# Moving the low-rank projection's PSUM output from the shared bank ring to the odd groups' sum bank

A Trainium2 kernel in raw Bass, reviewed for correctness before it was run.

## The reference

~~~python
import numpy as np
import jax
import jax.numpy as jnp
def _softmax(x, axis=-1):
    return jax.nn.softmax(x, axis=axis)
def _gelu(x):
    return jax.nn.gelu(x, approximate=True)
def _silu(x):
    return jax.nn.silu(x)
def _sigmoid(x):
    return jax.nn.sigmoid(x)
def _layernorm(x, axis=-1, eps=1e-05):
    m = jnp.mean(x, axis=axis, keepdims=True)
    v = jnp.var(x, axis=axis, keepdims=True)
    return (x - m) / jnp.sqrt(v + eps)
def _scatter_add(tgt, idx, src, axis=0):
    return tgt.at[idx].add(src)
def _segment_sum(src, seg, n):
    return jax.ops.segment_sum(src, seg, n)
kernel_name = 'mk_pixart_resid_d1_seqx_r4_c5c29e'
def setup_inputs(seed: int=0):
    np.random.seed(seed)
    _w = jnp.asarray
    def _rec_inputs():
        import jax
        import jax.numpy as jnp
        _rk = jax.random.key(seed)
        x = -0.0002928 + 1 * jax.random.normal(jax.random.fold_in(_rk, 1), (8, 256, 512), jnp.float32)
        _lenS = 256 - jax.random.randint(jax.random.fold_in(_rk, 7), (8,), 0, max(1, 256 // 4) + 1, jnp.int32)
        _lenS2 = 256 - jax.random.randint(jax.random.fold_in(_rk, 8), (8,), 0, max(1, 256 // 4) + 1, jnp.int32)
        _ctx_2048P = jax.random.normal(jax.random.fold_in(_rk, 11), (8, 16, 512), jnp.float32)
        _ctx_2048c = jax.random.dirichlet(jax.random.fold_in(_rk, 511), 0.3 * jnp.ones((16,), jnp.float32), (8, 256))
        _ctx_2048t = jnp.einsum('bsk,bkd->bsd', _ctx_2048c, _ctx_2048P)
        _ctx_2048t = _ctx_2048t * jax.lax.rsqrt(jnp.mean(jnp.square(_ctx_2048t)) + 1e-12) * 0.953939
        ctx_2048 = -1.39393e-06 + 0.999914 * (_ctx_2048t + 0.3 * jax.random.normal(jax.random.fold_in(_rk, 611), (8, 256, 512), jnp.float32))
        itok_B_779_1933 = jax.random.randint(jax.random.fold_in(_rk, 12), (8,), 779, 1934, jnp.int32)
        return (x, ctx_2048, itok_B_779_1933)
    x, ctx_2048, itok_B_779_1933 = _rec_inputs()
    def _L0_xcond_setup():
        import jax, jax.numpy as jnp
        import numpy as np
        NUM_HEADS = 8
        HEAD_DIM = 64
        AVG_K_LENGTH = 20
        SCALE = 1.0 / (HEAD_DIM ** 0.5 * float(np.log(AVG_K_LENGTH)))
        key = jax.random.key(seed)
        k1, k2, k3, k4 = jax.random.split(key, 4)
        B, HD, LQ, LK = (4, NUM_HEADS * HEAD_DIM, 512, 512)
        q = jax.random.normal(k1, (B, HD, LQ), dtype=jnp.float32)
        k = jax.random.normal(k2, (B, HD, LK), dtype=jnp.float32)
        v = jax.random.normal(k3, (B, HD, LK), dtype=jnp.float32)
        k_length = jax.random.randint(k4, (B,), 128, LK + 1, dtype=jnp.int32)
        return {'q': q, 'k': k, 'v': v, 'k_length': k_length}
    _L0_xcond_all = _L0_xcond_setup()
    _L0_xcond_in = {k: v for k, v in _L0_xcond_all.items() if k in ()}
    del _L0_xcond_all
    def _L0_ffn_setup():
        import jax, jax.numpy as jnp
        import numpy as np
        from jax import lax
        DIM = 512
        E = 8
        K = 2
        RANK = 32
        CAP_FACTOR = 1.25
        def gelu(x):
            return jax.nn.gelu(x, approximate=False)
        def _moe_forward(x, gate_w, w1, b1, w2, b2, wd, wu, sw1, sb1, sw2, sb2, swd, swu):
            B, S, D = x.shape
            T = B * S
            cap = max(1, int(T * CAP_FACTOR / E))
            xt = x.reshape(T, D)
            logits = xt @ gate_w
            probs_full = jax.nn.softmax(logits, axis=-1)
            top_p, top_i = lax.top_k(probs_full, K)
            out = jnp.zeros_like(xt)
            for k in range(K):
                e = top_i[:, k]
                w = top_p[:, k]
                onehot = jax.nn.one_hot(e, E, dtype=jnp.int32)
                pos_all = jnp.cumsum(onehot, axis=0) - 1
                pos = jnp.take_along_axis(pos_all, e[:, None], axis=1)[:, 0]
                keep = pos < cap
                pos_c = jnp.where(keep, pos, cap)
                buf = jnp.zeros((E, cap, D), x.dtype).at[e, pos_c].set(xt * keep[:, None].astype(x.dtype), mode='drop')
                h = gelu(jnp.einsum('ecd,edf->ecf', buf, w1) + b1[:, None, :])
                y = jnp.einsum('ecf,efd->ecd', h, w2) + b2[:, None, :]
                a = jnp.einsum('ecr,erd->ecd', gelu(jnp.einsum('ecd,edr->ecr', buf, wd)), wu)
                y = y + a
                tok = y[e, jnp.minimum(pos_c, cap - 1)]
                out = out + tok * keep[:, None].astype(x.dtype) * w[:, None]
            sh = gelu(xt @ sw1 + sb1) @ sw2 + sb2
            sh = sh + gelu(xt @ swd) @ swu
            out = out + 0.2 * sh
            return out.reshape(B, S, D)
        key = jax.random.key(seed)
        ks = jax.random.split(key, 16)
        s = 0.02
        d, h = (DIM, 4 * DIM)
        inp = {'x': jax.random.normal(ks[0], (4, 512, d), dtype=jnp.float32), 'gate_w': jax.random.normal(ks[1], (d, E), dtype=jnp.float32) * s, 'w1': jax.random.normal(ks[2], (E, d, h), dtype=jnp.float32) * s, 'b1': jnp.zeros((E, h), dtype=jnp.float32), 'w2': jax.random.normal(ks[3], (E, h, d), dtype=jnp.float32) * s, 'b2': jnp.zeros((E, d), dtype=jnp.float32), 'wd': jax.random.normal(ks[4], (E, d, RANK), dtype=jnp.float32) * s, 'wu': jax.random.normal(ks[5], (E, RANK, d), dtype=jnp.float32) * s, 'sw1': jax.random.normal(ks[6], (d, h), dtype=jnp.float32) * s, 'sb1': jnp.zeros((h,), dtype=jnp.float32), 'sw2': jax.random.normal(ks[7], (h, d), dtype=jnp.float32) * s, 'sb2': jnp.zeros((d,), dtype=jnp.float32), 'swd': jax.random.normal(ks[8], (d, RANK), dtype=jnp.float32) * s, 'swu': jax.random.normal(ks[9], (RANK, d), dtype=jnp.float32) * s}
        return inp
    _L0_ffn_all = _L0_ffn_setup()
    _L0_ffn_in = {k: v for k, v in _L0_ffn_all.items() if k in ('gate_w', 'w1', 'b1', 'w2', 'b2', 'wd', 'wu', 'sw1', 'sb1', 'sw2', 'sb2', 'swd', 'swu')}
    del _L0_ffn_all
    return {'x': x, 'ctx_2048': ctx_2048, 'itok_B_779_1933': itok_B_779_1933, 'L0_ffn_gate_w': _L0_ffn_in['gate_w'], 'L0_ffn_w1': _L0_ffn_in['w1'], 'L0_ffn_b1': _L0_ffn_in['b1'], 'L0_ffn_w2': _L0_ffn_in['w2'], 'L0_ffn_b2': _L0_ffn_in['b2'], 'L0_ffn_wd': _L0_ffn_in['wd'], 'L0_ffn_wu': _L0_ffn_in['wu'], 'L0_ffn_sw1': _L0_ffn_in['sw1'], 'L0_ffn_sb1': _L0_ffn_in['sb1'], 'L0_ffn_sw2': _L0_ffn_in['sw2'], 'L0_ffn_sb2': _L0_ffn_in['sb2'], 'L0_ffn_swd': _L0_ffn_in['swd'], 'L0_ffn_swu': _L0_ffn_in['swu']}
def reference(x, ctx_2048, itok_B_779_1933, L0_ffn_gate_w, L0_ffn_w1, L0_ffn_b1, L0_ffn_w2, L0_ffn_b2, L0_ffn_wd, L0_ffn_wu, L0_ffn_sw1, L0_ffn_sb1, L0_ffn_sw2, L0_ffn_sb2, L0_ffn_swd, L0_ffn_swu):
    import jax
    import jax.numpy as jnp
    def _L0_xcond_ref(q, k, v, k_length):
        import jax, jax.numpy as jnp
        import numpy as np
        NUM_HEADS = 8
        HEAD_DIM = 64
        AVG_K_LENGTH = 20
        SCALE = 1.0 / (HEAD_DIM ** 0.5 * float(np.log(AVG_K_LENGTH)))
        b, hd, lq = q.shape
        lk = k.shape[-1]
        d = hd // NUM_HEADS
        qh = q.reshape(b, NUM_HEADS, d, lq)
        kh = k.reshape(b, NUM_HEADS, d, lk)
        vh = v.reshape(b, NUM_HEADS, d, lk)
        s = SCALE * jnp.log(k_length.astype(jnp.float32))[:, None, None, None]
        attn = jnp.einsum('bhdq,bhdk->bhqk', qh, kh)
        attn = jax.nn.softmax(s * attn, axis=-1)
        out = jnp.einsum('bhqk,bhdk->bhdq', attn, vh)
        return out.reshape(b, hd, lq)
    def _L0_ffn_ref(x, gate_w, w1, b1, w2, b2, wd, wu, sw1, sb1, sw2, sb2, swd, swu):
        import jax, jax.numpy as jnp
        import numpy as np
        from jax import lax
        DIM = 512
        E = 8
        K = 2
        RANK = 32
        CAP_FACTOR = 1.25
        def gelu(x):
            return jax.nn.gelu(x, approximate=False)
        def _moe_forward(x, gate_w, w1, b1, w2, b2, wd, wu, sw1, sb1, sw2, sb2, swd, swu):
            B, S, D = x.shape
            T = B * S
            cap = max(1, int(T * CAP_FACTOR / E))
            xt = x.reshape(T, D)
            logits = xt @ gate_w
            probs_full = jax.nn.softmax(logits, axis=-1)
            top_p, top_i = lax.top_k(probs_full, K)
            out = jnp.zeros_like(xt)
            for k in range(K):
                e = top_i[:, k]
                w = top_p[:, k]
                onehot = jax.nn.one_hot(e, E, dtype=jnp.int32)
                pos_all = jnp.cumsum(onehot, axis=0) - 1
                pos = jnp.take_along_axis(pos_all, e[:, None], axis=1)[:, 0]
                keep = pos < cap
                pos_c = jnp.where(keep, pos, cap)
                buf = jnp.zeros((E, cap, D), x.dtype).at[e, pos_c].set(xt * keep[:, None].astype(x.dtype), mode='drop')
                h = gelu(jnp.einsum('ecd,edf->ecf', buf, w1) + b1[:, None, :])
                y = jnp.einsum('ecf,efd->ecd', h, w2) + b2[:, None, :]
                a = jnp.einsum('ecr,erd->ecd', gelu(jnp.einsum('ecd,edr->ecr', buf, wd)), wu)
                y = y + a
                tok = y[e, jnp.minimum(pos_c, cap - 1)]
                out = out + tok * keep[:, None].astype(x.dtype) * w[:, None]
            sh = gelu(xt @ sw1 + sb1) @ sw2 + sb2
            sh = sh + gelu(xt @ swd) @ swu
            out = out + 0.2 * sh
            return out.reshape(B, S, D)
        return _moe_forward(x, gate_w, w1, b1, w2, b2, wd, wu, sw1, sb1, sw2, sb2, swd, swu)
    x = x + _L0_xcond_ref(_layernorm(x, axis=-1), ctx_2048, ctx_2048, itok_B_779_1933)
    x = x + _L0_ffn_ref(_layernorm(x, axis=-1), L0_ffn_gate_w, L0_ffn_w1, L0_ffn_b1, L0_ffn_w2, L0_ffn_b2, L0_ffn_wd, L0_ffn_wu, L0_ffn_sw1, L0_ffn_sb1, L0_ffn_sw2, L0_ffn_sb2, L0_ffn_swd, L0_ffn_swu)
    return x
_drawn_inputs = setup_inputs
def setup_inputs(seed=0):
    import zlib
    import numpy as np
    out = dict(_drawn_inputs(seed))
    spreads = {'L0_ffn_b1': (0.0, 0.734),
     'L0_ffn_b2': (0.0, 0.387),
     'L0_ffn_sb1': (0.0, 0.8),
     'L0_ffn_sb2': (0.0, 0.545)}
    factors = {'L0_ffn_wd': 8.0, 'L0_ffn_wu': 8.0, 'L0_ffn_swd': 8.0, 'L0_ffn_swu': 8.0}
    for name, (base, spread) in spreads.items():
        noise = np.random.default_rng([zlib.crc32(name.encode()), seed]).standard_normal(out[name].shape)
        drawn = base * np.exp(spread * noise) if base else spread * noise
        out[name] = jnp.asarray(drawn.astype(out[name].dtype))
    for name, factor in factors.items():
        out[name] = (out[name] * factor).astype(out[name].dtype)
    return out
~~~

## The kernel before

This version passed the check below.

Parts that the change does not touch are left out, as marked.

~~~python
from contextlib import ExitStack
import concourse.bass as bass
from concourse import mybir
import itertools
import numpy as np
F32 = mybir.dt.float32
BF16 = mybir.dt.bfloat16
I32 = mybir.dt.int32
U16 = mybir.dt.uint16
ALU = mybir.AluOpType
ACT = mybir.ActivationFunctionType
X_AXIS = mybir.AxisListType.X
P = 128
B, C, L = 8, 256, 512
T, D = B * C, L
HEADS, HD = 8, 32
GROUPS = T // P
GH = P // HD
QT = L // P
UNITS = GH * QT
SCALE = 1.0 / (64 ** 0.5 * float(np.log(20)))
EPS = 1e-5
E, TOPK, RANK = 8, 2, 32
F = 4 * D
CAP = int(T * 1.25 / E)
SLOTS = TOPK * CAP
CH = SLOTS // P
KB, FB = D // P, F // P
PASS = 256
FIRST = [0, *range(1, GROUPS, PASS // P), GROUPS]
PASSES = len(FIRST) - 1
DROPPED = 1 << 14
STACK = 6
WIDE = RANK * 3
RANK_TILES = P // RANK
RANK_COLS = SLOTS // RANK_TILES
NX, NS = 4, 4
NPH = 8
NST = 3
WINDOWS = GROUPS // 2
SUMMED = [2, *range(4, GROUPS)]
EARLY = 8
LATE = 8
PREP = 3
AHEAD = 10
ONES = 3
PARTS = [0, 10, 14, GROUPS]
MOST = max(b - a for a, b in zip(PARTS, PARTS[1:]))
ROWS = T + SLOTS
TURNS = [(1, 2), (2, 2), (3, 12)]
# ... lines 51 to 57 left out
def work_order():
# ... lines 59 to 66 left out
    def value_step(g, t):
        for k in (1,) if g in SUMMED else range(2):
            add("values", g, t, k)
    def average(g):
# ... lines 71 to 113 left out
    def shared_up(p):
        add("rank", p)
        yield
        for fb in range(FB):
            add("up", p, fb)
            yield
    def shared_down(p, c):
        for fb in range(FB):
            add("down", p, c, fb)
            if fb == FB - 1:
                add("y", p, c)
# ... lines 125 to 149 left out
    def exponentials_and_down(w):
        downs = [shared_down(w - 1, c) for c in range(len(groups_of(w - 1)))]
        last = w == WINDOWS - 1
        for k, g in enumerate((2 * w, 2 * w + 1)):
# ... lines 154 to 163 left out
            for i in range(UNITS):
                if g in SUMMED and i % 2 and i > GH:
                    sums.append((g * UNITS + i, (g, i // GH, i % GH // 2)))
                add("exp", g, i)
# ... lines 168 to 182 left out
                if i >= (ONES if k else 5):
                    one_of(side, 1 if k == 0 and i < LATE else 2)
                if not k or not last:
                    one_of(first_part)
                if last and (k or not side):
                    if early:
                        one_of(early, 4)
# ... lines 190 to 192 left out
                one_of(downs, 2 if k == 0 and i < 2 else 1)
                if i % GH == 2 and (i > GH or k == 1):
                    value_step(*divmod(g * QT + i // GH - 1, QT))
                    if i < GH and g - 1 in SUMMED:
                        add("ones", g - 1)
            for _ in rows if k == 0 else ():
# ... lines 199 to 201 left out
    def up_pass(w):
# ... lines 203 to 216 left out
        for n, _ in enumerate(shared_up(w)):
# ... lines 218 to 222 left out
            if n == ONES - 1:
                value_step(b, QT - 1)
                if b in SUMMED:
                    add("ones", b)
            if w == 0 and n in (2, 3):
# ... lines 228 to 385 left out
    one_of(placed, 99)
    for _ in shared_up(PASSES - 1):
        one_of(routing, 5)
    one_of(routing, 99)
# ... lines 390 to 405 left out
    def last_downs():
        for p in range(PASSES - 2, PASSES):
            for c in range(len(groups_of(p))):
                yield from shared_down(p, c)
# ... lines 410 to 448 left out
def build(nc, x, ctx_in, itok, gate_w, w1, b1, w2, b2, wd, wu, sw1, sb1, sw2, sb2, swd, swu, out):
    stack = ExitStack()
    with stack:
        def sb(name, shape, dt):
            return stack.enter_context(nc.sbuf_tensor(name, shape, dt))
        def sem(name):
            return stack.enter_context(nc.semaphore(name))
# ... lines 456 to 459 left out
        parts_dram = nc.dram_tensor("split_parts", [2, 4, P, L], BF16, kind="Internal").ap()
        xn_rows = nc.dram_tensor("normed_rows", [ROWS, 2 * D], BF16, kind="Internal").ap()
        table = nc.dram_tensor("slot_table", [E * SLOTS, 2], I32, kind="Internal").ap()
# ... lines 463 to 512 left out
        QS, KS = zip(*[[at(f"{n}{i}", [P, GH, L], BF16, 2) for n in ("QS", "KS")] for i in range(NS)])
        VT = [at(f"VT{i}", [P, L], F32, 4) for i in range(2)]
# ... lines 515 to 524 left out
        MS = at("MS", [P, UNITS, HD], BF16, 2)
# ... lines 526 to 564 left out
        PB = stack.enter_context(nc.psum_tensor("banks", [P, 8, 512], F32))
# ... lines 566 to 580 left out
        s_parts, s_first_parts = sem("s_parts"), [sem(f"s_first_parts{i}") for i in range(2)]
        s_stack = [sem(f"s_stack{i}") for i in range(NS)]
        s_vt, s_vtc, s_vturn = sem("s_vt"), sem("s_vtc"), sem("s_vturn")
        s_score, s_max, s_ms, s_rows, s_row = (sem(n) for n in ("s_score", "s_max", "s_ms", "s_rows", "s_row"))
        s_st, s_exp = sem("s_st"), sem("s_exp")
        s_sum, s_ones = sem("s_sum"), sem("s_ones")
        s_pv, s_den, s_attn, s_out = (sem(n) for n in ("s_pv", "s_den", "s_attn", "s_out"))
        s_x1st = [sem(f"s_x1st{i}") for i in range(NX)]
        s_x2, s_x2r = sem("s_x2"), sem("s_x2r")
        s_x2st = [sem(f"s_x2st{i}") for i in range(2)]
        s_x2t, s_x2tc, s_gate, s_logit, s_xt = (sem(n) for n in ("s_x2t", "s_x2tc", "s_gate", "s_logit", "s_xt"))
        s_rank, s_low, s_up, s_gelu, s_rgelu = (sem(n) for n in ("s_rank", "s_low", "s_up", "s_gelu", "s_rgelu"))
        s_hha, s_hl = sem("s_hha"), sem("s_hl")
        s_down, s_y = sem("s_down"), sem("s_y")
        s_yst = [sem(f"s_yst{i}") for i in range(3)]
        s_last = sem("s_last")
        s_hstage = [sem(f"s_hstage{i}") for i in range(8)]
        s_stage = [sem(f"s_stage{i}") for i in range(NST)]
        s_whi, s_wlo, s_wlog = sem("s_whi"), sem("s_wlo"), sem("s_wlog")
        s_wd, s_wdc, s_wu, s_wuc, s_rankb = (sem(n) for n in ("s_wd", "s_wdc", "s_wu", "s_wuc", "s_rankb"))
        s_iota, s_fill, s_zero, s_spare = sem("s_iota"), sem("s_fill"), sem("s_zero"), sem("s_spare")
        s_rsub, s_rexp, s_counted, s_place, s_chosen, s_entry = (
            sem(n) for n in ("s_rsub", "s_rexp", "s_counted", "s_place", "s_chosen", "s_entry"))
        s_counts = sem("s_counts")
        s_scatter, s_table, s_others = sem("s_scatter"), sem("s_table"), sem("s_others")
        s_gather = [sem(f"s_gather{c}") for c in range(CH)]
        s_turned = sem("s_turned")
        s_ytc, s_yt = sem("s_ytc"), sem("s_yt")
        s_yturn, s_joined = sem("s_yturn"), sem("s_joined")
        CONSTANTS, FILLS = 9, NS + 3
        plan = work_order()
        nth, kinds = {}, {}
        for unit in plan:
            kinds[unit[0]] = kinds.get(unit[0], 0) + 1
            nth[unit] = kinds[unit[0]]
        score_bank, score_before, in_bank, last_first, taken = {}, {}, {}, {}, 0
        order = {unit: n for n, unit in enumerate(plan)}
        for unit in plan:
            if unit[0] in ("score", "exp"):
                _, g, i = unit
                w = g // 2
                first = w == 0 or (unit[0] == "score" and g == 2 and i < AHEAD)
                if unit[0] == "score" and i < EARLY and g % 2 == 0 and g > 2:
                    score_bank[unit] = 4 + i % 2
                    if i >= 2:
                        score_before[unit] = ("score", g, i - 2)
                elif unit[0] == "score" and i >= UNITS - LATE and g % 2 and g > 1:
                    score_bank[unit] = 2 + i % 2
                    if i >= UNITS - LATE + 2:
                        score_before[unit] = ("score", g, i - 2)
                    if score_bank[unit] == 2:
                        in_bank[2] = unit
                else:
                    if first:
                        ring = (0, 6, 1, 7)
                        b = ring[taken % len(ring)]
                        taken += 1
                    else:
                        third = unit[0] == "exp" and g < GROUPS - 2 and (i < GH if g % 2 else i >= UNITS - LATE + 3)
                        b = min((0, 1, 2) if third else (0, 1), key=lambda b: order.get(in_bank.get(b), -1))
                    score_bank[unit] = b
                    score_before[unit] = in_bank.get(b)
                    in_bank[b] = unit
                    if first:
                        last_first[b] = unit
        shared_bank_of, shared_before, shared_unit, turn_bank, had, ring_turn = {}, {}, [], {}, {}, 0
        for unit in plan:
            if unit == ("place", 0):
                first_place = len(shared_unit)
            if (unit[0] in ("rank", "up") or (unit[0] == "down" and unit[3] == 0)
                    or (unit[0] == "turn" and unit[1] and unit[1] % 2 == 0)):
                wider = unit[0] == "up" and unit[1] >= PASSES - 2 and (unit[1] == PASSES - 1 or unit[2] >= 2)
                ring = (6, 7, 0, 1) if wider else (6, 7)
                b = ring[ring_turn % len(ring)]
                ring_turn += 1
                shared_bank_of[unit[:3]], shared_before[unit[:3]] = b, had.get(b)
                had[b] = unit[:3]
                shared_unit.append(unit[:3])
            if unit[0] == "turn":
                turn_bank[unit[1]] = shared_bank_of.get(unit, 5)
        exps_by = {unit: sum(u[0] == "exp" for u in plan[:n]) for n, unit in enumerate(plan) if unit[0] == "scatter"}
        lows_by_fills = sum(unit[0] == "w_lo" for unit in plan[:plan.index(("fills", 1))])
        def place_bank(part):
            return (shared_bank_of[shared_unit[first_place]], 2, 5)[part]
        def sum_no(g, t, j):
            return 6 * SUMMED.index(g) + 2 * max(t - 1, 0) + j + 1
        def up_no(p, fb):
            return p * FB + fb + 1
        def e_up_no(e, fb):
            return PASSES * FB + e * FB + fb + 1
        def down_no(p):
            return FIRST[p + 1]
        def e_down_no(e, d):
            return GROUPS + e * KB + d + 1
        def e_y_no(e, c):
            return GROUPS + e * CH + c + 1
        def yst_before(n, r):
            return 16 * ((n - r + 2) // 3)
        def low_no(e):
            return PASSES + e + 1
        def split_no(j):
            return 8 + j + 1
        def sync_program(sp):
            dma = nc.sync.dma_start
            def load_quarter(n):
                e, q = divmod(n, 8)
                src = (w1[e].rearrange("(k p) f -> p k f", p=P)[:, :, q * 512:q * 512 + 512] if q < 4
                       else w2[e].rearrange("(k p) d -> p k d", p=P)[:, (q - 4) * 4:(q - 4) * 4 + 4, :])
                dma(stage[n % NST][:, :].rearrange("p (a w) -> p a w", w=512), src).then_inc(s_stage[n % NST], 16)
            for unit in plan:
                kind = unit[0]
                if kind == "load":
                    g = unit[1]
                    rows = slice(P * g, P * g + P)
                    if g >= NX:
                        sp.wait_ge(s_x2, g - NX + 1)
                        sp.wait_ge(s_x1st[g % NX], 16 * (g // NX))
                    dma(xin[g % NX][:, :], x_rows[rows, :]).then_inc(s_x[g % NX], 16)
                elif kind == "c_load":
                    g = unit[1]
                    rows = slice(P * g, P * g + P)
                    if g >= 2:
                        sp.wait_ge(s_clo, g - 1)
                        sp.wait_ge(s_khi, g - 1)
                        sp.wait_ge(s_vt, g - 1)
                    dma(cin[g % 2][:, :], ctx_rows[rows, :]).then_inc(s_c[g % 2], 16)
                elif kind == "small":
                    dma(scale_i[:, :], itok.rearrange("(a b) -> a b", a=1).partition_broadcast(P).rearrange("p a b -> p (a b)")).then_inc(s_small, 16)
                    dma(gate[:, :, :], gate_w.rearrange("(k p) e -> p k e", p=P)).then_inc(s_small, 16)
                    dma(b1rows[:, :], b1.rearrange("e (c p) -> (e c) p", p=P)).then_inc(s_small, 16)
                    dma(sb1rows[:, :], sb1.rearrange("(c p) -> c p", p=P)).then_inc(s_small, 16)
                    dma(b2f[0:E, :], b2).then_inc(s_small, 16)
                    dma(b2f[E:E + 1, :], sb2.rearrange("(a d) -> a d", a=1)).then_inc(s_small, 16)
                elif kind == "store":
                    g = unit[1]
# ... lines 716 to 756 left out
                elif kind == "wu":
# ... lines 758 to 761 left out
                    else:
                        sp.wait_ge(s_wuc, nth[unit] - 1)
                        sp.wait_ge(s_down, down_no(PASSES - 1) if e == 0 else e_down_no(e - 1, KB - 1))
                        for j in range(3):
                            dma(wuf[j * RANK:(j + 1) * RANK, :], wu[e]).then_inc(s_wu, 16)
# ... lines 767 to 955 left out
        def act_program(act):
            act.wait_ge(s_pool, CONSTANTS)
            for unit in plan:
                kind = unit[0]
                if kind == "x_hi" and unit[1] != 1 or kind == "k_hi":
                    g = unit[1]
                    if g >= 2:
# ... lines 963 to 995 left out
                elif kind == "exp":
# ... lines 997 to 1003 left out
                    was_g, was_i = divmod(n - NPH, UNITS)
                    if was_g in SUMMED:
                        act.wait_ge(s_sum, sum_no(was_g, was_i // GH, was_i % GH // 2))
                    ac.activation(prob[n % NPH], bank(score_bank[unit]), ACT.Exp,
# ... lines 1008 to 1024 left out
                elif kind == "w_split":
# ... lines 1026 to 1031 left out
                    ac.activation(dst, hstage[n].rearrange("p (a w) -> p a w", w=512), ACT.Copy).then_inc(s_whi, 1)
                elif kind == "rank":
                    p = unit[1]
                    act.wait_ge(s_rank, p + 1)
                    if p:
                        act.wait_ge(s_low, p)
                    b = shared_bank_of["rank", p]
                    w = P * len(groups_of(p))
                    q = w // RANK_TILES
                    for c in range(RANK_TILES):
                        issued = ac.activation(lowf[0:RANK, c * q:(c + 1) * q], bank(b)[c * RANK:(c + 1) * RANK, 0:q], ACT.Gelu)
                    issued.then_inc(s_rgelu, 1)
                elif kind == "up":
                    _, p, fb = unit
                    n = p * FB + fb
# ... lines 1047 to 1049 left out
                    if n >= 4:
                        act.wait_ge(s_hl, n - 3)
                    b = shared_bank_of["up", p, fb]
                    w = P * len(groups_of(p))
                    h_out = hf[n % 2][:, n % 4 // 2 * PASS:][:, 0:w]
                    ac.activation(h_out, bank(b)[:, 0:w], ACT.Gelu, bias=sb1cols[:, fb:fb + 1]).then_inc(s_gelu, 1)
                    if p < PASSES - 1:
                        act.wait_ge(s_gelu, n + 1)
                        if p and fb == 0:
                            act.wait_ge(s_down, down_no(p - 1))
                        ac.activation(shh[:, fb, 0:w], h_out, ACT.Copy).then_inc(s_hha, 1)
                elif kind == "y":
# ... lines 1062 to 1064 left out
                    if n >= 3:
                        act.wait_ge(s_yst[n % 3], 16 * (n // 3))
                    b = shared_bank_of["down", p, c]
                    ac.activation(yout[n % 3][:, :], bank(b), ACT.Copy, scale=0.2).then_inc(s_y, 1)
                elif kind == "route" and unit[2] == 2:
# ... lines 1070 to 1073 left out
                elif kind == "e_split":
# ... lines 1075 to 1077 left out
                    if q < 4:
                        if q == 0:
                            act.wait_ge(s_up, up_no(PASSES - 1, FB - 1) if e == 0 else e_up_no(e - 1, FB - 1))
                        dst = w1h[:, :, q * 512:q * 512 + 512]
                    else:
                        if q == 4:
                            act.wait_ge(s_down, down_no(PASSES - 1) if e == 0 else e_down_no(e - 1, KB - 1))
                        dst = w2h[:, (q - 4) * 4:(q - 4) * 4 + 4, :]
                    ac.activation(dst, stage[j % NST][:, :].rearrange("p (a w) -> p a w", w=512), ACT.Copy).then_inc(s_whi, 1)
                elif kind == "e_rank":
                    e = unit[1]
                    act.wait_ge(s_rank, PASSES + e + 1)
                    act.wait_ge(s_low, low_no(e) - 1)
                    b0 = pair("e_rank", e, 0)
                    for c in range(RANK_TILES):
                        issued = ac.activation(lowf[0:RANK, c * RANK_COLS:(c + 1) * RANK_COLS],
                                               bank(b0)[c * RANK:(c + 1) * RANK, 0:RANK_COLS], ACT.Gelu)
                    issued.then_inc(s_rgelu, 1)
                elif kind == "e_up":
                    _, e, fb = unit
                    n = e * FB + fb
                    act.wait_ge(s_up, e_up_no(e, fb))
                    act.wait_ge(s_hl, PASSES * FB + max(n - 1, 0))
                    b0 = pair("e_up", e, fb)
                    ac.activation(by_choice(hf[n % 2][:, :]), PB[:, b0:b0 + 2, 0:CAP], ACT.Gelu,
# ... lines 1103 to 1144 left out
        def dve_program(dve):
# ... lines 1146 to 1151 left out
            for unit in plan:
# ... lines 1153 to 1231 left out
                elif kind == "sum":
# ... lines 1233 to 1235 left out
                    if t == 1 and j == 0:
                        if g == SUMMED[0]:
                            dve.wait_ge(s_wlog, 32)
                        else:
                            dve.wait_ge(s_ones, SUMMED.index(g))
                    if t > 1:
                        dve.wait_ge(s_sum, sum_no(g, t, j) - 2)
                    dv.tensor_tensor(prob_sum[:, pairs], prob_pairs[j] if t == 1 else prob_sum[:, pairs],
                                     prob_pairs[t % 2 * 2 + j], ALU.add).then_inc(s_sum, 1)
                elif kind == "den":
                    _, g, k = unit
                    by_block = rden[:, :].rearrange("p (b r) -> p b r", r=HD)
                    if k == 0:
                        dve.wait_ge(s_pv, QT * (g + 1))
                        if g in SUMMED:
                            dve.wait_ge(s_ones, SUMMED.index(g) + 1)
                        if g:
                            dve.wait_ge(s_out, g)
                        dv.transpose(rden[:, :], bank(3 if g % 2 else 5)).then_inc(s_den, 1)
                    elif k == 1:
                        dve.wait_ge(s_den, g + 1)
                        link(dv.reciprocal(rblock[:, :], by_block[:, :, 0]))
                    else:
# ... lines 1259 to 1299 left out
                elif kind == "wd":
                    e, n = unit[1], nth[unit]
                    dve.wait_ge(s_wd, 16 * n)
                    if e < E:
                        dve.wait_ge(s_rank, PASSES + e)
                    link(dv.tensor_copy(wdh[:, :, :], wdf[:, :, :]))
                    dve.wait_ge(s_dve, chain)
                    dv.tensor_tensor(wdl[:, :, :], wdf[:, :, :], wdh[:, :, :], ALU.subtract).then_inc(s_wdc, 1)
                elif kind == "wu":
                    e, n = unit[1], nth[unit]
                    dve.wait_ge(s_wu, 48 * n)
                    if e < E:
                        dve.wait_ge(s_down, down_no(PASSES - 1) if e == 0 else e_down_no(e - 1, KB - 1))
                    link(dv.tensor_copy(wus[0:WIDE, :], wuf[:, :]))
                    dve.wait_ge(s_dve, chain)
                    dv.tensor_tensor(wus[64:96, :], wuf[64:96, :], wus[64:96, :], ALU.subtract).then_inc(s_wuc, 1)
                elif kind in ("rank", "e_rank"):
                    m = unit[1] if kind == "rank" else PASSES + unit[1]
                    o = low[m % 2]
                    dve.wait_ge(s_rgelu, m + 1)
                    if m >= 2:
                        dve.wait_ge(s_down, down_no(m - 2) if m - 2 < PASSES else e_down_no(m - 2 - PASSES, KB - 1))
                    w = P * len(groups_of(m)) if kind == "rank" else SLOTS
                    link(dv.tensor_copy(o[0:RANK, 0:w], lowf[0:RANK, 0:w]))
                    link(dv.tensor_copy(o[2 * RANK:3 * RANK, 0:w], lowf[0:RANK, 0:w]))
                    dve.wait_ge(s_dve, chain)
                    dv.tensor_tensor(o[RANK:2 * RANK, 0:w], lowf[0:RANK, 0:w], o[0:RANK, 0:w], ALU.subtract).then_inc(s_low, 1)
                elif kind == "up":
                    _, p, fb = unit
                    n = p * FB + fb
                    w = P * len(groups_of(p))
                    h_out = hf[n % 2][:, n % 4 // 2 * PASS:][:, 0:w]
                    if p < PASSES - 1:
                        if n == 0:
                            dve.wait_ge(s_wlog, 28)
                        dve.wait_ge(s_hha, n + 1)
                        dv.tensor_tensor(shl[:, fb, 0:w], h_out, shh[:, fb, 0:w], ALU.subtract).then_inc(s_hl, 1)
                    else:
                        dve.wait_ge(s_gelu, n + 1)
                        if fb == 0:
                            dve.wait_ge(s_pv, GROUPS * QT)
                            dve.wait_ge(s_ones, len(SUMMED))
                        link(dv.tensor_copy(last_hh[:, fb, :], h_out))
                        dve.wait_ge(s_dve, chain)
                        dv.tensor_tensor(last_hl[:, fb, :], h_out, last_hh[:, fb, :], ALU.subtract).then_inc(s_hl, 1)
                elif kind == "e_up":
# ... lines 1346 to 1348 left out
                    if fb == 0:
                        dve.wait_ge(s_down, down_no(PASSES - 1) if e == 0 else e_down_no(e - 1, KB - 1))
                    link(dv.tensor_copy(hh[:, fb, :], hf[n % 2][:, :]))
                    dve.wait_ge(s_dve, chain)
# ... lines 1353 to 1461 left out
        def pe_program(pe):
# ... lines 1463 to 1465 left out
            def used_cols(e, j):
                return nc.tensor.shape_register(TOPK * (e % 2) + j)
            def shared_bank(unit):
                turn = shared_unit[first_place] if unit[0] == "place" else unit
                if turn == shared_unit[first_place] and turn == unit:
                    pe.wait_ge(s_chosen, 1)
                b, was = shared_bank_of[turn], shared_before[turn]
                if was is None:
                    if b > 5:
                        was = last_first[b]
                        pe.wait_ge(s_max if was[0] == "score" else s_exp, nth[was])
                    else:
                        pe.wait_ge(s_exp, UNITS * GROUPS)
                elif was[0] == "rank":
                    pe.wait_ge(s_rgelu, was[1] + 1)
                elif was[0] == "up":
                    pe.wait_ge(s_gelu, up_no(was[1], was[2]))
                elif was[0] == "turn":
# ... lines 1484 to 1487 left out
            def wait_for_pair(kind, e, k):
# ... lines 1489 to 1492 left out
                if k == 0:
                    pe.wait_ge(s_rgelu, PASSES + e + 1)
                elif k <= FB:
                    pe.wait_ge(s_gelu, e_up_no(e, k - 1))
                else:
                    pe.wait_ge(s_ytc, e * KB + k - FB)
            for unit in plan:
# ... lines 1500 to 1514 left out
                elif kind == "score":
# ... lines 1516 to 1521 left out
                    elif i == 0:
                        pe.wait_ge(s_stack[s], 16 * STACK * (g // NS + 1))
                    if score_bank[unit] == 4 and i == 0 or score_bank[unit] in (2, 3) and i == UNITS - LATE:
                        pe.wait_ge(s_den, g - 1)
                        pe.wait_ge(s_attn, g - 1)
                    was = score_before.get(unit)
# ... lines 1528 to 1532 left out
                    if g == 0:
                        rows = slice(HD * h, HD * h + HD)
                        for k, (q, c) in enumerate(((0, 2), (1, 2), (0, 3))):
                            issued = mm(bank(score_bank[unit]), split[g][rows, q, t * P:t * P + P], split[g][rows, c, :],
                                        start=k == 0, stop=k == 2)
                        issued.then_inc(s_score, 1)
                    else:
                        mm(bank(score_bank[unit]), QS[s][0:96, h, t * P:t * P + P], KS[s][0:96, h, :],
                           start=True, stop=True).then_inc(s_score, 1)
                elif kind == "rows":
                    g = unit[1]
                    pe.wait_ge(s_ms, g + 1)
                    if g % 2:
                        b = 3
                        if g > 1:
                            pe.wait_ge(s_den, g - 1)
                    else:
                        b = 4
                        pe.wait_ge(s_vtc, min(g + 2, NS))
                    for t in range(QT):
                        for h in range(GH):
                            issued = mm(bank(b)[HD * h:HD * h + HD, t * P:t * P + P], MS[:, h * QT + t, :], identb[:, :],
                                        start=True, stop=True)
                    issued.then_inc(s_rows, 1)
                elif kind == "exp":
                    _, g, i = unit
                    t, h = divmod(i, GH)
                    s = g % NS
                    if i == 0 and g < NS:
                        pe.wait_ge(s_fills, g + 1)
                    if i == 0 and g == 0:
                        pe.wait_ge(s_stack[0], 16 * STACK)
                    if t == 0:
                        pe.wait_ge(s_row, GH * g + h + 1)
                    was = score_before[unit]
                    if was[0] == "score":
                        pe.wait_ge(s_max, nth[was])
                    else:
                        pe.wait_ge(s_exp, nth[was])
                    mm(bank(score_bank[unit]), KS[s][:, h, t * P:t * P + P], QS[s][:, h, :], start=True, stop=True).then_inc(s_st, 1)
                elif kind == "values":
                    _, g, t, k = unit
                    n0 = g * UNITS + t * GH
                    b_out, b_sum = (2, 3) if g % 2 else (4, 5)
                    if k == 0 or g in SUMMED:
                        pe.wait_ge(s_exp, n0 + GH)
                        if t == 0:
                            pe.wait_ge(s_vtc, g + 1)
                            pe.wait_ge(s_row, GH * (g + 1))
                            if g == 0:
                                pe.wait_ge(s_biasc, 2)
                            elif g % 2 == 0:
                                pe.wait_ge(s_logit, g)
                            if g == GROUPS - 1:
                                pe.wait_ge(s_chosen, 2)
                    for h in range(GH):
                        cols = slice(HD * h, HD * h + HD)
                        issued = mm(bank(b_out if k else b_sum)[cols, :],
                                    VT[g % 2][:, t * P + HD * h:t * P + HD * h + HD] if k else ones_f[:, :],
                                    prob[(n0 + h) % NPH], start=t == 0, stop=t == QT - 1)
                    if k == 1:
                        issued.then_inc(s_pv, 1)
                elif kind == "ones":
                    g = unit[1]
                    pe.wait_ge(s_sum, sum_no(g, QT - 1, 1))
                    for h in range(GH):
                        issued = mm(bank(3 if g % 2 else 5)[HD * h:HD * h + HD, :], ones_f[:, :], prob_sum[:, h * L:h * L + L],
                                    start=True, stop=True)
                    issued.then_inc(s_ones, 1)
                elif kind == "turn":
                    g = unit[1]
                    pe.wait_ge(s_x2, g + 1)
                    b = turn_bank[g]
                    if g and g % 2 == 0:
                        shared_bank(unit)
                    elif g == 1:
                        pe.wait_ge(s_logit, 1)
                    elif g % 2 and g + 1 < GROUPS:
                        pe.wait_ge(s_max, nth["score", g + 1, EARLY - 1])
                    elif g:
                        pe.wait_ge(s_den, g)
                    for k in range(KB):
                        issued = tr(bank(b)[:, k * P:k * P + P], x2s[g % 2][:, k * P:k * P + P], ident[:, :])
                    issued.then_inc(s_x2t, 1)
                elif kind == "gate":
                    g = unit[1]
                    b = turn_bank[g]
                    pe.wait_ge(s_x2tc, g + 1)
                    pe.wait_ge(s_small, 96)
                    for k in range(KB):
                        issued = mm(bank(b)[:, 0:E], x2t[:, k, :], gate[:, k, :], start=k == 0, stop=k == KB - 1)
                    issued.then_inc(s_gate, 1)
                elif kind == "rank":
                    p = unit[1]
                    pe.wait_ge(s_xt, FIRST[p + 1])
                    w = P * len(groups_of(p))
                    pe.wait_ge(s_wdc, 1)
                    b = shared_bank(unit)
                    n = 0
                    q = w // RANK_TILES
                    for weights, data in ((wdh, xth[p % 2]), (wdh, xtl[p % 2]), (wdl, xth[p % 2])):
                        for kb in range(KB):
                            n += 1
                            for c in range(RANK_TILES):
                                issued = mm(bank(b)[c * RANK:(c + 1) * RANK, 0:q], weights[:, kb, :],
                                            data[:, kb, c * q:(c + 1) * q], start=n == 1, stop=n == 3 * KB)
                    issued.then_inc(s_rank, 1)
                elif kind == "up":
                    _, p, fb = unit
                    if p == 0 and fb == 0:
                        pe.wait_ge(s_whi, 4)
                        pe.wait_ge(s_wlog, 16)
                    b = shared_bank(unit)
                    f0 = fb * P
                    w = P * len(groups_of(p))
                    n = 0
                    for weights, data in ((w1h, xth[p % 2]), (w1h, xtl[p % 2]), (w1l, xth[p % 2])):
                        for kb in range(KB):
                            n += 1
                            issued = mm(bank(b)[:, 0:w], weights[:, kb, f0:f0 + P], data[:, kb, 0:w], start=n == 1, stop=n == 3 * KB)
                    issued.then_inc(s_up, 1)
                elif kind == "down":
                    _, p, c, fb = unit
                    cols = slice(c * P, c * P + P)
                    if fb == 0:
                        b_down = shared_bank(unit[:3])
                        pe.wait_ge(s_low, p + 1)
                        if p == 0 and c == 0:
                            pe.wait_ge(s_wuc, 1)
                            pe.wait_ge(s_rankb, 48)
                            pe.wait_ge(s_whi, 8)
                            pe.wait_ge(s_wlog, 32)
                        mm(bank(b_down), low[p % 2][:, cols], wus[:, :], start=True, stop=False)
                    if c == 0:
                        pe.wait_ge(s_hl, up_no(p, fb))
                    hi, lo = (shh, shl) if p < PASSES - 1 else (last_hh, last_hl)
                    for k, (a, w) in enumerate(((hi, w2h), (hi, w2l), (lo, w2h))):
                        issued = mm(bank(b_down), a[:, fb, cols], w[:, fb, :], start=False, stop=(fb, k) == (FB - 1, 2))
                    if fb == FB - 1:
                        issued.then_inc(s_down, 1)
                elif kind == "place":
                    part = unit[1]
                    first, last = PARTS[part:part + 2]
                    n_all = (last - first) * TOPK * E
                    b = place_bank(part)
                    pe.wait_ge(s_counted, part + 1)
                    if part == 0:
                        shared_bank(unit)
                    else:
                        pe.wait_ge(s_max, UNITS * GROUPS)
                    if part == 2:
                        pe.wait_ge(s_logit, GROUPS)
                        totals = bank(5)[:, P:P + TOPK * E]
                        mm(totals, ones[:, :], earlier[:, GROUPS - 1, :], start=True, stop=False)
                        mm(totals, ones[:, :], onehotb[:, GROUPS - 1, :], start=False, stop=True)
                    mm(bank(b)[:, 0:n_all], before[:, :], onehotb[:, first:last, :].rearrange("p g k -> p (g k)"), start=True, stop=False)
                    mm(bank(b)[:, 0:n_all], ones[:, :], earlier[:, first:last, :].rearrange("p g k -> p (g k)"),
                       start=False, stop=True).then_inc(s_place, 1)
                elif kind == "experts":
                    pe.wait_ge(s_pv, GROUPS * QT)
                    pe.wait_ge(s_exp, GROUPS * UNITS)
                    pe.wait_ge(s_logit, GROUPS)
                    pe.wait_ge(s_chosen, 3)
                    pe.wait_ge(s_counts, 2)
                    pe.wait_ge(s_den, GROUPS)
                    pe.wait_ge(s_attn, GROUPS)
                elif kind in ("e_rank", "e_up"):
# ... lines 1700 to 1736 left out
                elif kind == "e_down":
# ... lines 1738 to 1741 left out
                    if fb == 0:
# ... lines 1743 to 1750 left out
                        for j in range(TOPK):
                            mm(bank(b0 + j)[:, skips[j]:CAP].shape_from_register(used_cols(e, j)), wus[:, rows],
                               of_choice(low[(PASSES + e) % 2][:, :], j, skips[j]).shape_from_register(used_cols(e, j)), start=True, stop=False)
                    if d == 0:
                        pe.wait_ge(s_hl, e_up_no(e, fb))
# ... lines 1756 to 1765 left out
                elif kind == "e_last":
                    fb = unit[1]
                    cols = slice(0, P)
                    if fb == 0:
                        mm(bank(6), low[(PASSES + E - 1) % 2][:, cols], wus[:, :], start=True, stop=False)
                    for k, (a, w) in enumerate(((hh, w2h), (hh, w2l), (hl, w2h))):
                        issued = mm(bank(6), a[:, fb, cols], w[:, fb, :], start=False, stop=(fb, k) == (FB - 1, 2))
# ... lines 1773 to 1800 left out
_INPUTS = ["x", "ctx_2048", "itok_B_779_1933", "L0_ffn_gate_w", "L0_ffn_w1", "L0_ffn_b1", "L0_ffn_w2", "L0_ffn_b2",
           "L0_ffn_wd", "L0_ffn_wu", "L0_ffn_sw1", "L0_ffn_sb1", "L0_ffn_sw2", "L0_ffn_sb2", "L0_ffn_swd", "L0_ffn_swu"]
def kernel(**inputs):
# ... lines 1804 to 1807 left out
    for name in _INPUTS:
        a = np.ascontiguousarray(inputs[name])
        arrays[f"in_{name}"] = a
        args.append(nc.dram_tensor(f"in_{name}", a.shape, mybir.dt.from_np(a.dtype), kind="ExternalInput").ap())
    out = nc.dram_tensor("out_rows", (ROWS, D), F32, kind="ExternalOutput").ap()
# ... lines 1813 to 1816 left out
~~~

## The change

The rank product of each shared pass took a turn in the two-bank ring (6, 7) and delayed the first up products behind it. For an odd group in `SUMMED`, bank 3 stays empty between the row maxima and the single `ones` product, so the rank product of passes 2 to 7 is placed there. `ones` of that group then waits for the rank GELU to have read the bank. The last pass has no such group and uses bank 3 after the last denominator has been read.

~~~diff
--- before.py
+++ after.py
@@ -642,13 +642,17 @@
                     score_before[unit] = in_bank.get(b)
                     in_bank[b] = unit
                     if first:
                         last_first[b] = unit
+        def rank_in_sums(p):
+            return p == PASSES - 1 or 2 * p + 1 in SUMMED
         shared_bank_of, shared_before, shared_unit, turn_bank, had, ring_turn = {}, {}, [], {}, {}, 0
         for unit in plan:
             if unit == ("place", 0):
                 first_place = len(shared_unit)
-            if (unit[0] in ("rank", "up") or (unit[0] == "down" and unit[3] == 0)
+            if unit[0] == "rank" and rank_in_sums(unit[1]):
+                shared_bank_of[unit] = 3
+            elif (unit[0] in ("rank", "up") or (unit[0] == "down" and unit[3] == 0)
                     or (unit[0] == "turn" and unit[1] and unit[1] % 2 == 0)):
                 wider = unit[0] == "up" and unit[1] >= PASSES - 2 and (unit[1] == PASSES - 1 or unit[2] >= 2)
                 ring = (6, 7, 0, 1) if wider else (6, 7)
                 b = ring[ring_turn % len(ring)]
@@ -1594,8 +1598,10 @@
                         issued.then_inc(s_pv, 1)
                 elif kind == "ones":
                     g = unit[1]
                     pe.wait_ge(s_sum, sum_no(g, QT - 1, 1))
+                    if g % 2:
+                        pe.wait_ge(s_rgelu, g // 2 + 1)
                     for h in range(GH):
                         issued = mm(bank(3 if g % 2 else 5)[HD * h:HD * h + HD, :], ones_f[:, :], prob_sum[:, h * L:h * L + L],
                                     start=True, stop=True)
                     issued.then_inc(s_ones, 1)
@@ -1626,9 +1632,11 @@
                     p = unit[1]
                     pe.wait_ge(s_xt, FIRST[p + 1])
                     w = P * len(groups_of(p))
                     pe.wait_ge(s_wdc, 1)
-                    b = shared_bank(unit)
+                    b = 3 if rank_in_sums(p) else shared_bank(unit)
+                    if p == PASSES - 1:
+                        pe.wait_ge(s_den, GROUPS)
                     n = 0
                     q = w // RANK_TILES
                     for weights, data in ((wdh, xth[p % 2]), (wdh, xtl[p % 2]), (wdl, xth[p % 2])):
                         for kb in range(KB):
~~~

## The check

The check is the build for the chip, then a run in the instruction-level simulator with its race detector on. The run must end, and the outputs must be finite and agree with the reference within bounds. The ways it can end:

A. it passes
B. a data race: two accesses to the same memory (SBUF, PSUM or DRAM) that nothing orders, a PSUM bank conflict among them
C. a semaphore race: a wait that different increments can meet, or an increment or clear that is not ordered with a wait and can change what the wait sees
D. deadlock or hang: instructions wait on each other for ever, whether the build finds the cycle, the simulator stops, or the run times out
E. NaN or inf turns up in an output or on the way
F. wrong values: finite, but they differ from the reference by more than the check allows
G. a read of memory that was never written or still holds another tile's data, or an access out of bounds
H. the build refuses the kernel: no space, an operand or instruction that the hardware rules do not allow, or a check of the builder such as low-precision accumulation
I. the chip stops the program with an error

## The review, before the run

**Sizes.** `FIRST` is [0,1,3,5,7,9,11,13,15,16], so `PASSES` is 9. `SUMMED` is 2 and 4 to 15. `rank_in_sums(p)` is false for p = 0 and 1 (groups 1 and 3) and true for p = 2 to 8. Groups 1 and 3 still put their k = 0 value sums in bank 3, and their passes stay on the ring.

**Bank 3 before rank(p), p = 2..7, g = 2p+1.** This place deserves the least trust, because the new branch has no wait of its own for the bank.
- Earlier users are the late odd scores of g and then `rows` of g.
- `rows` waits `s_ms, g + 1` and `s_den, g - 1`.
- The reader of the rows signals `s_row`. PE passes `pe.wait_ge(s_row, GH * g + h + 1)` for all four heads in exp(g, 0..3). It also passes `s_row, GH * (g + 1)` in values(g, 0).
- Both come earlier in the PE program: `up_pass` follows the window's exponentials and issues only the last value step.
- Values of a summed g write only bank 2. An exp unit may take banks 0, 1 or 2, never 3.

**Bank 3 after rank(p).** ACT reads `shared_bank_of["rank", p]`, now 3, and increments `s_rgelu`.
- The next writer is `ones` of g, which waits `s_rgelu, g // 2 + 1` = p+1, the right count.
- `ones` starts a fresh group over all four quadrants and 512 columns, so den reads no rank residue.
- Next-window scores in bank 3 wait `s_den, g - 1`, which is past that den.

**Deadlock on the new waits.** In `shared_up`, n = 0 is rank and n = 1, 2 are up 0 and up 1. `ones` is added at n = `ONES - 1` = 2, so PE has issued rank before it waits for the GELU. ACT's rank needs `s_rank, p + 1` and `s_low, p`, both from earlier work. For p = 8, `s_den, 16` is already implied by `s_xt, 16`, since group 15 is transposed only after its attention output.

**Bank 3 after rank(8).** PE runs up(8, 0..15) on four banks. up(8, 4) waits for the GELU of up(8, 0), which ACT runs after rank(8). Expert work follows those ups, so bank 3 has been read. down(8) also waits `s_low, 9`.

**Ring with ranks removed.** With W, X, rank, up0, up1, rank used to wait for W and up0 for X. Now up0 waits for W and up1 for X. Each wait moves later and none points at a unit still open.
- `shared_before` is rebuilt from `had`, so changed parity is followed.
- About seven fewer turns shift the wide ring. up(7, 2) now lands on bank 6 behind up(7, 0). Banks 0 and 1 are still first entered behind `s_exp, 256`, which values(15, 3) has already met.
- The last downs move to 6, 7, 6, each behind ACT's read of its previous owner.

**place(0).** It borrows the bank of the next ring unit. If that was a rank, it becomes the following up. The bank lookup, the previous-owner wait and the `s_chosen` wait all use the same `shared_unit[first_place]`. PE reaches up later than rank, so `s_chosen` cannot become circular. No rank in bank 3 calls `shared_bank`, so the missing `shared_before` key is never read.

**PSUM rules.** The Trainium skill's PSUM page says a starting matmul clears bits over its bank and the written 32-partition quadrants. The four rank tiles occupy separate quadrants, as before. Bank 3 is never read by ACT or DVE while PE writes it.

**Semaphores.** `s_rgelu` comes only from ACT and `s_den` only from DVE, in order. The new waits add no second source.

**Shapes and numerics.** Operands, widths (64 columns per tile, 32 in the first and last passes) and products are unchanged.

**Remaining doubt.** Hidden units, such as the V transposes or the expert pair banks, might use bank 3 or assume the old 6/7 parity. The visible waits give no sign of it.

Chances: A 0.86, B 0.07, C 0.01, D 0.03, E 0.005, F 0.01, G 0.005, H 0.005, I 0.005.

Forecast: A

## The result

The version passed the check. It also gave the right result on a Trainium2 chip.

## An earlier try

An earlier version of this change failed with a data race:

~~~text
PsumBankConflict: PSUM bank conflict (core 0): Activation READ(banks) and the earlier PE WRITE(banks) both use PSUM bank 6, partitions 0-31, and nothing orders them: the earlier instruction is PE instruction #273 and engine Activation is only synchronized with PE instructions through #260. Two engines may not access one 2048-byte PSUM bank within the same 32-partition quadrant at the same time, reads included and whether or not their bytes overlap (here partitions 0-127 on PE and 0-31 on Activation): the bank is one single-ported RAM per partition and the hardware does not arbitrate. On trn2 the NEFF runs to completion and NRT reports TRAINIUM_NC_ERROR_TYPE_PSUM_COLLISION (NRT_EXEC_COMPLETED_WITH_ERR, code 1004), a colliding read can return corrupted data and a colliding Activation or DVE write is mostly dropped; measured for every pairing of a PE write, an Activation read or write and a DVE read or write in one block, clean across quadrants and across banks. Order the two with a semaphore wait, or put them on different banks. (neuron-cc's scheduler fences such pairs, in a pass concourse does not run; Tile serializes the accesses to each PSUM bank.)
[cut]
~~~

From that version to this one:

~~~diff
--- before.py
+++ after.py
@@ -637,26 +637,27 @@
                         taken += 1
                     else:
                         third = unit[0] == "exp" and g < GROUPS - 2 and (i < GH if g % 2 else i >= UNITS - LATE + 3)
                         b = min((0, 1, 2) if third else (0, 1), key=lambda b: order.get(in_bank.get(b), -1))
                     score_bank[unit] = b
                     score_before[unit] = in_bank.get(b)
                     in_bank[b] = unit
                     if first:
                         last_first[b] = unit
+        def rank_in_sums(p):
+            return p == PASSES - 1 or 2 * p + 1 in SUMMED
         shared_bank_of, shared_before, shared_unit, turn_bank, had, ring_turn = {}, {}, [], {}, {}, 0
         for unit in plan:
             if unit == ("place", 0):
                 first_place = len(shared_unit)
-            if unit[0] == "rank":
-                b = (6, 7)[ring_turn % 2]
-                shared_bank_of[unit], shared_before[unit] = b, had.get(b)
-            elif (unit[0] == "up" or (unit[0] == "down" and unit[3] == 0)
+            if unit[0] == "rank" and rank_in_sums(unit[1]):
+                shared_bank_of[unit] = 3
+            elif (unit[0] in ("rank", "up") or (unit[0] == "down" and unit[3] == 0)
                     or (unit[0] == "turn" and unit[1] and unit[1] % 2 == 0)):
                 wider = unit[0] == "up" and unit[1] >= PASSES - 2 and (unit[1] == PASSES - 1 or unit[2] >= 2)
                 ring = (6, 7, 0, 1) if wider else (6, 7)
                 b = ring[ring_turn % len(ring)]
                 ring_turn += 1
                 shared_bank_of[unit[:3]], shared_before[unit[:3]] = b, had.get(b)
                 had[b] = unit[:3]
                 shared_unit.append(unit[:3])
             if unit[0] == "turn":
@@ -1036,19 +1037,19 @@
                 elif kind == "rank":
                     p = unit[1]
                     act.wait_ge(s_rank, p + 1)
                     if p:
                         act.wait_ge(s_low, p)
                     b = shared_bank_of["rank", p]
                     w = P * len(groups_of(p))
                     q = w // RANK_TILES
                     for c in range(RANK_TILES):
-                        issued = ac.activation(lowf[0:RANK, c * q:(c + 1) * q], bank(b)[c * RANK:(c + 1) * RANK, PASS:PASS + q], ACT.Gelu)
+                        issued = ac.activation(lowf[0:RANK, c * q:(c + 1) * q], bank(b)[c * RANK:(c + 1) * RANK, 0:q], ACT.Gelu)
                     issued.then_inc(s_rgelu, 1)
                 elif kind == "up":
                     _, p, fb = unit
                     n = p * FB + fb
                     act.wait_ge(s_up, n + 1)
                     if p == 0 and fb == 0:
                         act.wait_ge(s_wlog, 28)
                     if n >= 4:
                         act.wait_ge(s_hl, n - 3)
@@ -1473,18 +1474,20 @@
                 if turn == shared_unit[first_place] and turn == unit:
                     pe.wait_ge(s_chosen, 1)
                 b, was = shared_bank_of[turn], shared_before[turn]
                 if was is None:
                     if b > 5:
                         was = last_first[b]
                         pe.wait_ge(s_max if was[0] == "score" else s_exp, nth[was])
                     else:
                         pe.wait_ge(s_exp, UNITS * GROUPS)
+                elif was[0] == "rank":
+                    pe.wait_ge(s_rgelu, was[1] + 1)
                 elif was[0] == "up":
                     pe.wait_ge(s_gelu, up_no(was[1], was[2]))
                 elif was[0] == "turn":
                     pe.wait_ge(s_logit, was[1] + 1)
                 else:
                     pe.wait_ge(s_y, FIRST[was[1]] + was[2] + 1)
                 return b
             def wait_for_pair(kind, e, k):
                 n = pair_no(kind, e, k) - 3
@@ -1590,18 +1593,20 @@
                         cols = slice(HD * h, HD * h + HD)
                         issued = mm(bank(b_out if k else b_sum)[cols, :],
                                     VT[g % 2][:, t * P + HD * h:t * P + HD * h + HD] if k else ones_f[:, :],
                                     prob[(n0 + h) % NPH], start=t == 0, stop=t == QT - 1)
                     if k == 1:
                         issued.then_inc(s_pv, 1)
                 elif kind == "ones":
                     g = unit[1]
                     pe.wait_ge(s_sum, sum_no(g, QT - 1, 1))
+                    if g % 2:
+                        pe.wait_ge(s_rgelu, g // 2 + 1)
                     for h in range(GH):
                         issued = mm(bank(3 if g % 2 else 5)[HD * h:HD * h + HD, :], ones_f[:, :], prob_sum[:, h * L:h * L + L],
                                     start=True, stop=True)
                     issued.then_inc(s_ones, 1)
                 elif kind == "turn":
                     g = unit[1]
                     pe.wait_ge(s_x2, g + 1)
                     b = turn_bank[g]
                     if g and g % 2 == 0:
@@ -1622,26 +1627,28 @@
                     pe.wait_ge(s_small, 96)
                     for k in range(KB):
                         issued = mm(bank(b)[:, 0:E], x2t[:, k, :], gate[:, k, :], start=k == 0, stop=k == KB - 1)
                     issued.then_inc(s_gate, 1)
                 elif kind == "rank":
                     p = unit[1]
                     pe.wait_ge(s_xt, FIRST[p + 1])
                     w = P * len(groups_of(p))
                     pe.wait_ge(s_wdc, 1)
-                    b = shared_bank(unit)
+                    b = 3 if rank_in_sums(p) else shared_bank(unit)
+                    if p == PASSES - 1:
+                        pe.wait_ge(s_den, GROUPS)
                     n = 0
                     q = w // RANK_TILES
                     for weights, data in ((wdh, xth[p % 2]), (wdh, xtl[p % 2]), (wdl, xth[p % 2])):
                         for kb in range(KB):
                             n += 1
                             for c in range(RANK_TILES):
-                                issued = mm(bank(b)[c * RANK:(c + 1) * RANK, PASS:PASS + q], weights[:, kb, :],
+                                issued = mm(bank(b)[c * RANK:(c + 1) * RANK, 0:q], weights[:, kb, :],
                                             data[:, kb, c * q:(c + 1) * q], start=n == 1, stop=n == 3 * KB)
                     issued.then_inc(s_rank, 1)
                 elif kind == "up":
                     _, p, fb = unit
                     if p == 0 and fb == 0:
                         pe.wait_ge(s_whi, 4)
                         pe.wait_ge(s_wlog, 16)
                     b = shared_bank(unit)
                     f0 = fb * P
~~~

## Which parts matter

Each of these was run through the same check:

- the change without its part at lines 1598 to 1598 (from `for h in range(GH):`) of the kernel before: passed the check

## Why

Each move into bank 3 needs two orderings: the earlier users must be finished before the rank product writes, and ACT must have read the product before the next write.

**Entry, passes 2 to 7.** With g = 2p + 1, the earlier users of bank 3 are the late scores of g and then `rows`. `rows` waits `pe.wait_ge(s_ms, g + 1)` and `pe.wait_ge(s_den, g - 1)`. The exponentials then wait `pe.wait_ge(s_row, GH * g + h + 1)`, and the first value step of g waits `pe.wait_ge(s_row, GH * (g + 1))`. All of these stand before the rank product in PE's program, so the new branch needs no wait of its own. The reader behind `s_row` is in lines left out. The passing run agrees that the bank is free.

**Which passes.** Groups 1 and 3 have k = 0 steps whose sums accumulate in bank 3 from t = 0 to t = 3. The last step is added at `n == ONES - 1`, after rank. A rank product there would write inside an open accumulation. By the Trainium skill's page on PSUM, its starting matmul would also clear the bits that make later products add. The test `2 * p + 1 in SUMMED` keeps passes 0 and 1 on the ring. The opposite choice was not run.

**Exit, passes 2 to 7.** `ones` is the next writer of bank 3. The added wait `pe.wait_ge(s_rgelu, g // 2 + 1)` has the right count, since g // 2 = p. Yet the version without that part also passed, so this wait is not what the check depended on. Up 0 and up 1, which stand between rank and `ones`, wait for earlier owners of banks 6 and 7, so they do not explain it.

One candidate is DVE. Its rank unit waits `dve.wait_ge(s_rgelu, m + 1)`, and `ones` waits for `s_sum`. If the last sum of g follows rank in the plan, `s_sum` already carries the order. The lines that place the sums are left out, so this is unsettled. The added wait states the order directly.

**Last pass.** `pe.wait_ge(s_den, GROUPS)` puts rank 8 after the last transpose out of bank 3. Up 4 of that pass reuses the bank of up 0 in the four-bank ring and waits for its GELU. ACT runs that GELU after the rank GELU, so later writers stand behind the read.

**The ring.** A rank product that stays on the ring advances `ring_turn` and enters `had`, and the next owner waits `pe.wait_ge(s_rgelu, was[1] + 1)`. The earlier try did neither. It gave rank the bank of the next turn in columns from `PASS`, so the next up in the two-bank ring took that bank behind the same old owner and did not wait for the rank GELU.

The tool reported exactly such a pair: "Activation READ(banks) and the earlier PE WRITE(banks) both use PSUM bank 6, partitions 0-31". Disjoint columns did not help, because the conflict is judged by bank and quadrant.

Removing the turns leaves the ring consistent. Up 0 of pass 7 has turn 134: 2 ranks, 112 ups, 13 downs and 7 turns precede it. It takes bank 6. Up 2 has turn 136, takes bank 6 again and waits for up 0.

## On a chip

The chip run gave the right result, so little is left open. The Trainium skill's page on PSUM says that colliding reads near the edge of the overlap can be wrong without an error being raised, so one correct run does not prove an order; the waits quoted above and the simulator's race detector do more there.

## The review in hindsight

The forecast was right. The deciding step was naming the entry into bank 3 as least trusted, "because the new branch has no wait of its own for the bank", and closing it with the `s_row` waits that stand earlier in PE's program. The ring arithmetic also holds: up 2 of pass 7 on bank 6 and the last downs on 6, 7, 6 both follow from a count of the turns.

One point is right but stops early. For the exit it wrote "`ones` of g, which waits `s_rgelu, g // 2 + 1` = p+1, the right count", and looked no further. The version without that wait passed, so that line is not shown to be needed, and the review did not follow the other path that the visible DVE code suggests, through its rank unit and `s_sum`. The claim that `s_xt` at 16 already implies `s_den` at 16 leans on lines left out. For the order the explicit wait makes it unnecessary, and the passing run shows that the wait does not hang.

## What to carry to other kernels

When a product moves to another PSUM bank, find what frees the bank before it and what reads it before the next writer, and check both against the waits already in program order. Sharing a bank in disjoint columns does not separate two engines: the earlier try failed on one bank and quadrant. When a unit borrows a bank from a ring, check that the next owner waits for the borrower's reader: either the borrower takes a turn and is recorded as owner, or a wait is written for it, as `shared_bank` does for `place` with `pe.wait_ge(s_chosen, 1)`. A wait whose removal still passes may be redundant, so do not name it as the only guard.
